# A change to a kernel

A Trainium2 kernel in raw Bass. Each change is traced through the code before it is run; then its result is given, and at the end why.

## The inputs

The reference program's inputs, by name, type and shape:

~~~text
x: float32 [8, 256, 128]
ctx_1024: float32 [8, 256, 128]
mask_Bx1xSxS2_ik1: int32 [8, 1, 256, 256]
L0_attn_w_qkv: float32 [384, 128]
L0_attn_w_out: float32 [128, 128]
L0_attn_fc_code: float32 [1, 16, 2, 8]
L0_xattn_igate_kernel: float32 [384, 4]
L0_xattn_igate_bias: float32 [4]
L0_xattn_fgate_kernel: float32 [384, 4]
L0_xattn_fgate_bias: float32 [4]
L0_xattn_rms_scale: float32 [32]
L0_ffn_W_fc: float32 [512, 128]
L0_ffn_ln_w: float32 [512]
L0_ffn_ln_b: float32 [512]
L0_ffn_W_proj: float32 [128, 512]
L1_attn_norm_w: float32 [128]
L1_attn_norm_b: float32 [128]
L1_attn_in_w: float32 [256, 128]
L1_attn_in_b: float32 [256]
L1_attn_conv_w: float32 [128, 1, 3]
L1_attn_conv_b: float32 [128]
L1_attn_dt_w: float32 [64, 128]
L1_attn_dt_b: float32 [64]
L1_attn_b_w: float32 [64, 128]
L1_attn_b_b: float32 [64]
L1_attn_c_w: float32 [64, 128]
L1_attn_c_b: float32 [64]
L1_attn_a_log: float32 [64]
L1_attn_d: float32 [128]
L1_attn_out_w: float32 [128, 192]
L1_attn_out_b: float32 [128]
L1_xattn_Wk: float32 [128, 128]
L1_xattn_bk: float32 [128]
L1_xattn_Wq: float32 [128, 128]
L1_xattn_bq: float32 [128]
L1_xattn_Wv: float32 [128, 128]
L1_xattn_bv: float32 [128]
L1_xattn_W1: float32 [128, 512]
L1_xattn_b1: float32 [512]
L1_xattn_W2: float32 [512, 128]
L1_xattn_b2: float32 [128]
L1_ffn_W_in: float32 [21840, 128]
L1_ffn_b_in: float32 [21840]
L1_ffn_W_out: float32 [128, 21840]
L2_attn_Wq: float32 [128, 128]
L2_attn_Wk: float32 [128, 128]
L2_attn_Wv: float32 [128, 128]
L2_attn_Wo: float32 [128, 128]
L2_xattn_Wv: float32 [8, 8]
L2_xattn_Wk: float32 [8, 8]
L2_xattn_Wq: float32 [8, 8]
L2_xattn_Wo: float32 [128, 128]
L2_xattn_bo: float32 [128]
L2_ffn_router_w: float32 [128, 8]
L2_ffn_router_b: float32 [8]
L2_ffn_sw1: float32 [128, 256]
L2_ffn_sb1: float32 [256]
L2_ffn_sw2: float32 [256, 128]
L2_ffn_sb2: float32 [128]
L2_ffn_rw1: float32 [8, 128, 256]
L2_ffn_rb1: float32 [8, 256]
L2_ffn_rw2: float32 [8, 256, 128]
L2_ffn_rb2: float32 [8, 128]
L3_attn_W_dq: float32 [32, 128]
L3_attn_W_uq: float32 [128, 32]
L3_attn_W_dkv: float32 [32, 128]
L3_attn_W_uk: float32 [128, 32]
L3_attn_W_uv: float32 [128, 32]
L3_attn_W_o: float32 [128, 128]
L3_xattn_Wq1: float32 [128, 128]
L3_xattn_Wk1: float32 [128, 128]
L3_xattn_Wv1: float32 [128, 128]
L3_xattn_Wq2: float32 [128, 128]
L3_xattn_Wk2: float32 [128, 128]
L3_xattn_Wv2: float32 [128, 128]
L3_xattn_fc1_w: float32 [128, 128]
L3_xattn_fc1_b: float32 [128]
L3_xattn_fc2_w: float32 [128, 128]
L3_xattn_fc2_b: float32 [128]
L3_xattn_ln1_g: float32 [128]
L3_xattn_ln1_b: float32 [128]
L3_xattn_ln2_g: float32 [128]
L3_xattn_ln2_b: float32 [128]
L3_xattn_ln3_g: float32 [128]
L3_xattn_ln3_b: float32 [128]
L3_ffn_w_ln1: float32 [128]
L3_ffn_Wq: float32 [128, 1024]
L3_ffn_Wkva: float32 [128, 48]
L3_ffn_Wkvb: float32 [16, 512]
L3_ffn_Wo: float32 [1024, 128]
L3_ffn_w_ln2: float32 [128]
L3_ffn_Wgate: float32 [128, 8]
L3_ffn_expert_bias: float32 [8]
L3_ffn_Wg: float32 [8, 128, 64]
L3_ffn_Wu: float32 [8, 128, 64]
L3_ffn_Wd: float32 [8, 64, 128]
L3_ffn_sWg: float32 [1, 128, 64]
L3_ffn_sWu: float32 [1, 128, 64]
L3_ffn_sWd: float32 [1, 64, 128]
~~~

## The kernel

This version passes the check below. Parts that the changes do not touch are left out, as marked.

~~~python
from contextlib import ExitStack
import numpy as np
import concourse.bass as bass
from concourse import mybir
F32 = mybir.dt.float32
BF16 = mybir.dt.bfloat16
I32 = mybir.dt.int32
U32 = mybir.dt.uint32
ALU = mybir.AluOpType
ACT = mybir.ActivationFunctionType
AX = mybir.AxisListType
P = 128
B = 8
T = 256
D = 128
NT = B * T // P
# ... lines 17 to 63 left out
        last = v.tensor_scalar(dst[:, j, :], tiles_of(g.x, t, j), g.moments[:, n, 0:1].rearrange("p n o -> p (n o)"),
                               g.rstd[:, n], ALU.subtract, ALU.mult)
# ... lines 66 to 68 left out
        last = v.bn_stats(g.x_stats[:, bass.ds(t * TILES + j, 1), :].rearrange("p n s -> p (n s)"), tiles_of(g.x, t, j))
# ... lines 70 to 209 left out
def layer0_mlstm(nc, g, w):
    NH, HD = 4, 32
    V1 = HD + 1
    WIDE = T + P
    ALL = NT * P
    I_AT = 32
    with ExitStack() as ctx:
# ... lines 217 to 227 left out
        decay = sb("decay", [P, SEQS, NH, WIDE])
        weight = sb("weight", [P, NH, WIDE])
# ... lines 230 to 252 left out
        turns = [slice(t * COLS, (t + 1) * COLS) for t in range(TURNS)]
# ... lines 254 to 265 left out
        def _(v):
# ... lines 267 to 274 left out
            for part in turns:
                last = v.tensor_tensor_scan(f_sum[:, part], STARTS, f_log[:, part], 0.0, ALU.mult, ALU.add)
            gate_step(last)
            gate_step(v.tensor_tensor(g_rows[:, :], g_rows[:, :], f_sum[:, :], ALU.subtract))
            for part in turns:
                last = v.tensor_tensor_scan(m_rows[:, part], FLOOR, g_rows[:, part], -1e30, ALU.add, ALU.max)
# ... lines 281 to 284 left out
            def mask(t, s):
                tiles = slice(s * HALVES, (s + 1) * HALVES)
# ... lines 287 to 291 left out
                v.tensor_tensor(decay[:, s, :, T:WIDE], ps_m[:, :, P:T], diagonal, ALU.add).then_inc(masked, 1)
            def turn(t, is_last):
                step = Chain(v, steps, t, 10)
                for s in range(SEQS):
                    n = t * SEQS + s
                    v.wait_ge(decay_ready, n + 1)
                    for pair in range(NH // 2):
# ... lines 299 to 301 left out
                        hh = slice(2 * pair, 2 * pair + 2)
                        v.scalar_tensor_tensor(weight[:, hh, :], ps_kq[:, hh, 0:WIDE], HD ** -0.5, decay[:, s, hh, :],
# ... lines 304 to 345 left out
        def _(pe):
# ... lines 347 to 361 left out
            for j in range(NT):
                for k, rows in enumerate((g_rows, least)):
                    last = pe.matmul(cols_ps[:, j, k, :], rows[:, j * P:(j + 1) * P], g.ident[0:NH, 0:NH],
# ... lines 365 to 373 left out
            def turn(t, is_last):
                pe.wait_ge(key_ready, t + 1)
                for s in range(SEQS):
                    n = t * SEQS + s
                    pe.wait_ge(weighted, n * 2)
                    for pair in range(NH // 2):
                        for half, part, at, queries in ((0, slice(0, T), 0, T), (1, slice(T, WIDE), P, P)):
                            for h in (2 * pair, 2 * pair + 1):
                                rows = slice(HD * h, HD * (h + 1))
                                last = pe.matmul(ps_kq[:, h, part], keyT[rows, s * T + half * P:s * T + (half + 1) * P],
                                                 queryT[rows, s * T + at:s * T + at + queries], start=True, stop=True)
# ... lines 385 to 391 left out
                    for h in range(NH):
# ... lines 393 to 395 left out
                        last = pe.matmul(out_of[:, 1, h, :], weight[:, h, T:WIDE], value(1), start=False, stop=True)
# ... lines 397 to 404 left out
        def _(a):
# ... lines 406 to 420 left out
            with a.Fori(0, TURNS) as t:
                for s in range(SEQS):
                    a.wait_ge(cols_ready, t * SEQS + s + 1)
                    a.wait_ge(masked, t * SEQS + s + 1)
                    for h in range(NH):
                        for half, part in enumerate((slice(0, T), slice(T, WIDE))):
                            last = a.activation(decay[:, s, h, part], decay[:, s, h, part], ACT.Exp,
# ... lines 428 to 431 left out
def layer0_ternary_ffn(nc, g, w):
    HID = 512
    CHUNKS = HID // P
    with ExitStack() as ctx:
# ... lines 436 to 441 left out
        hidden = sb("hidden", [P, NT, HID])
# ... lines 443 to 457 left out
        def _(v):
# ... lines 459 to 471 left out
            def take_hidden_stats(t):
                v.wait_ge(gelu_ready, t + 1)
                for j in range(TILES):
                    n = bass.ds(t * TILES + j, 1)
                    last = v.bn_stats(h_stats[:, n, :].rearrange("p o s -> p (o s)"),
                                      hidden[:, n, :].rearrange("p o h -> p (o h)"))
# ... lines 478 to 490 left out
            def normalise_hidden(t):
                for j in range(TILES):
                    n = bass.ds(t * TILES + j, 1)
                    h = hidden[:, n, :].rearrange("p o h -> p (o h)")
# ... lines 495 to 542 left out
        def _(a):
            with a.Fori(0, TURNS) as t:
# ... lines 545 to 548 left out
                a.activation(hidden[:, bass.ds(t * TILES, TILES), :], ps_h[:, :, :], ACT.Gelu).then_inc(gelu_ready, 1)
# ... lines 550 to 557 left out
def layer1_state_space(nc, g, w):
    S = 64
    PAD = T + 2
    with ExitStack() as ctx:
# ... lines 562 to 588 left out
        def _(v):
# ... lines 590 to 617 left out
            def turn(t, is_last):
# ... lines 619 to 632 left out
                for s in range(SEQS):
                    c = slice(s * T, (s + 1) * T)
# ... lines 635 to 649 left out
        def _(pe):
# ... lines 651 to 660 left out
            def turn(t, is_last):
# ... lines 662 to 671 left out
                for j in range(TILES):
                    c = slice(j * P, (j + 1) * P)
# ... lines 674 to 722 left out
def attention16(nc, g, w, name, tag, scale, from_x, causal, values_from_x=False, tail=None):
    NH, HD = 16, 8
    PIECES = 3
    PRODUCTS = ((0, 0), (1, 0), (2, 0), (0, 1), (1, 1), (0, 2))
    STEP = 8
    STACK = STEP * HD
    MAX_ROW = len(PRODUCTS)
    V1 = 32
    WIDE = T + P if causal else 2 * T
    PAIRS = NH // 2
    UNITS = B
# ... lines 734 to 739 left out
    RINGS, HELD, KEPT = 4, 4, 4
    STACK_DMAS = 2 * len(PRODUCTS) + 1
    with ExitStack() as ctx:
# ... lines 743 to 748 left out
        queries, keys = (sb(n, [P, RINGS, PAIRS, T], BF16) for n in ("queries", "keys"))
# ... lines 750 to 753 left out
        probs, sumsT = sb("probs", [P, HELD, 2, WIDE]), sb("sumsT", [P, 2, T])
# ... lines 755 to 757 left out
        ident16 = sb("ident16", [P, P], BF16)
        if causal:
            masks = sb("masks", [P, 4, P], BF16)
        else:
            mask_int = sb("mask_int", [P, 2, 2, HALVES, T], I32)
            masks = sb("masks", [P, RINGS, 2, HALVES, T], BF16)
# ... lines 764 to 767 left out
        constant_rows = [sem(f"constant_rows{ring}") for ring in range(RINGS)]
# ... lines 769 to 801 left out
        by_parts = lambda a: a.rearrange("p (j k) -> p j k", j=3)[:, 0::2, :]
        @block.sync
        def _(sp):
# ... lines 805 to 814 left out
            def stack(u):
                for which, dst in enumerate((queries, keys)):
                    sp.wait_ge(split, 2 * u + which + 1)
                    if which == 0:
                        if u >= RINGS:
                            sp.wait_ge(shifted, (u - RINGS + 1) * PAIRS)
                        sp.dma_start(queries[MAX_ROW::STEP, u % RINGS, :, :], zeros[:, :]).then_inc(stacked[u % 2], 16)
                    if which == 1 and u == 0:
                        continue
                    for slot, of in enumerate(PRODUCTS):
                        sp.dma_start(dst[slot::STEP, u % RINGS, :, :], pieces[:, which, of[which], :]).then_inc(stacked[u % 2], 16)
            def store_rows(u):
                sp.wait_ge(max_split, u + 1)
                for k in range(PIECES):
                    sp.dma_start(queries[MAX_ROW + STEP * k::STACK, u % RINGS, :, :], max_pieces[:, u % 2, k, :])\
# ... lines 830 to 832 left out
            for slot in slots:
                if norm_in(slot) is not None and not causal:
# ... lines 835 to 839 left out
                if v_in(slot) == 0:
                    for ring in range(1, RINGS):
                        set_constant_rows(ring)
        @block.gpsimd
        def _(pool):
# ... lines 845 to 848 left out
            pool.memset(max_keys[STACK:STACK + PIECES * PAIRS, :], 1.0).then_inc(max_keys_ready, 1)
            pool.wait_ge(max_keys_ready, 2)
            step = Chain(pool, pool_steps)
            def split_in_three(u, which):
                part = lambda k: pieces[:, which, k, :]
# ... lines 854 to 857 left out
                step(pool.tensor_copy(part(0), left))
                step(pool.tensor_tensor(left, left, part(0), ALU.subtract))
                step(pool.tensor_copy(part(1), left))
                pool.tensor_tensor(part(2), left, part(1), ALU.subtract).then_inc(split, 1)
            def make_masks(u):
                pool.wait_ge(mask_loaded[u % 2], (u // 2 + 1) * 32)
                if u >= RINGS:
                    pool.wait_ge(shifted, (u - RINGS + 1) * PAIRS)
                pool.tensor_scalar(masks[:, u % RINGS, :, :, :], mask_int[:, u % 2, :, :, :], 0.0, -1e20, ALU.is_equal, ALU.mult)\
                    .then_inc(mask_ready, 1)
            for slot in slots:
# ... lines 869 to 872 left out
                if v_in(slot) is not None and not causal:
                    make_masks(v_in(slot))
        @block.vector
        def _(v):
# ... lines 877 to 884 left out
            def take_maxima(r):
# ... lines 886 to 891 left out
                if causal:
                    v.tensor_reduce(peaks[:, 0, :], scores[:, :, 0:P], AX.X, ALU.max, negate=True)
                    last = v.tensor_reduce(peaks[:, 1, :], scores[:, :, P:WIDE], AX.X, ALU.max, negate=True)
# ... lines 895 to 898 left out
            def split_maxima(u):
                rows, left = ps_p[0:NH, 0:T], max_rest[:, u % 2, :]
                part = lambda k: max_pieces[:, u % 2, k, :]
# ... lines 902 to 904 left out
                step(v.tensor_copy(part(0), rows))
                v.tensor_tensor(left, rows, part(0), ALU.subtract).then_inc(maxima_taken, 1)
                v.wait_ge(maxima_taken, u + 1)
                step(v.tensor_copy(part(1), left))
                v.tensor_tensor(part(2), left, part(1), ALU.subtract).then_inc(max_split, 1)
# ... lines 910 to 920 left out
            def add(u):
                of = slice(u * HALVES, (u + 1) * HALVES)
# ... lines 923 to 936 left out
            v.tensor_copy(ident16[:, :], g.ident)
            if causal:
                for i, m in enumerate(causal):
                    last = v.tensor_copy(masks[:, i, :], w[m])
# ... lines 941 to 956 left out
            if tail == "mlp":
                for t in range(TURNS):
                    of = slice(t * TILES, (t + 1) * TILES)
# ... lines 960 to 969 left out
        def _(pe):
# ... lines 971 to 977 left out
            def take_sum_bank(kind, of):
                n = sum_uses.index((kind, of))
                if n >= 1:
                    before, which = sum_uses[n - 1]
                    pe.wait_ge(divided if before == "back" else sums_ready, which + 1)
# ... lines 983 to 996 left out
            def project_values(u):
                out = take_side_bank("v", u)
                src = xnT[:, :] if values_from_x else context_of(u)
                for half in range(HALVES):
                    at = slice(half * P, (half + 1) * P)
# ... lines 1002 to 1005 left out
            def stack_of(of, u, p, i, at, n):
                return of[STACK * i:STACK * (i + 1), u % RINGS, p, at:at + n]
            def score(r):
                u, p = divmod(r, PAIRS)
                if p == 0:
                    pe.wait_ge(stacked[u % 2], (u // 2 + 1) * STACK_DMAS * 16)
                    if u < RINGS:
                        pe.wait_ge(constant_rows[u], 48)
                if r >= 2:
                    pe.wait_ge(max_ready, r - 1)
                for half, out in enumerate((slice(0, P), slice(P, WIDE)) if causal else (slice(0, T), slice(T, WIDE))):
                    for i in range(2):
                        pe.matmul(ps_s[:, r % 2, i, out], stack_of(queries, u, p, i, half * P, P),
                                  stack_of(keys, u, p, i, 0, out.stop - out.start), start=half == 0, stop=False)
            def shift(r):
                u, p = divmod(r, PAIRS)
                if p == 0:
                    pe.wait_ge(rows_stored[u % 2], (u // 2 + 1) * PIECES * 16)
                if r >= 1:
                    pe.wait_ge(exped, r)
                for half, out in enumerate((slice(0, T), slice(T, WIDE))):
                    n = out.stop - out.start
                    for i in range(2):
                        pe.matmul(ps_z[:, i, out], stack_of(keys, u, p, i, half * P, P), stack_of(queries, u, p, i, T - n, n),
                                  start=half == 0, stop=False)
            def hide(banks, u, kind):
                for i in range(2):
                    if causal:
                        last = pe.matmul(by_parts(banks[:, i, 0:WIDE]), ident16[:, :], masks[:, 2 * kind:2 * kind + 2, :],
                                         start=False, stop=True)
                    else:
                        last = pe.matmul(banks[:, i, :], ident16[:, :], masks[:, u % RINGS, kind, :, :].rearrange("p j k -> p (j k)"),
                                         start=False, stop=True)
                return last
            def weigh(n):
                u, group = divmod(n, GROUPS)
                out = take_sum_bank("weigh", n)
                pe.wait_ge(exped, 2 * n + 2)
                if group == 0:
                    pe.wait_ge(v_taken, u + 1)
                for half, (a, at) in enumerate(((0, 0), (P if causal else 0, T))):
                    for i in range(SIDE):
                        r = 2 * n + i // 2
                        last = pe.matmul(out[V1 * i:V1 * (i + 1), a:T], v_ones[:, u % KEPT, half, SIDE * group + i, :],
                                         probs[:, r % HELD, i % 2, at:at + T - a], start=half == 0, stop=half == 1)
                last.then_inc(weighed, 1)
            def turn_maxima(u):
                out = take_side_bank("maxima", u)
                pe.wait_ge(max_ready, (u + 1) * PAIRS)
                for half in range(HALVES):
                    last = pe.matmul(out[0:NH, half * P:(half + 1) * P], minus_max[:, u % 2, half, :], g.ident, start=True, stop=True)
                last.then_inc(maxima_made, 1)
            def turn_back(n):
# ... lines 1059 to 1069 left out
            def project_out(u):
                out = take_side_bank("y", u)
                pe.wait_ge(mix_taken, u + 1)
                for half in range(HALVES):
                    at = slice(half * P, (half + 1) * P)
# ... lines 1075 to 1077 left out
            for slot in slots:
# ... lines 1079 to 1083 left out
                if not causal and unit_at(slot) is not None:
# ... lines 1085 to 1132 left out
        def _(a):
# ... lines 1134 to 1153 left out
            def take_probs(r):
# ... lines 1155 to 1157 left out
                a.activation(probs[:, r % HELD, :, :], ps_z[:, :, 0:WIDE], ACT.Exp, scale=scale).then_inc(exped, 1)
# ... lines 1159 to 1196 left out
def layer1_attention(nc, g, w):
    attention16(nc, g, w, "L1_xattn", "x1_", 1.0, from_x=True, causal=("mask0", "mask1", "mask0T", "mask1T"), tail="mlp")
def layer2_masked_attention(nc, g, w):
    attention16(nc, g, w, "L2_xattn", "x2_", D ** -0.5, from_x=False, causal=None, tail="linear")
def layer3_latent_attention(nc, g, w):
    with ExitStack() as ctx:
# ... lines 1203 to 1234 left out
        attention16(nc, g, weights, "L3_attn", "a3_", 8 ** -0.5, from_x=True, causal=("mask", "mask", "maskT", "maskT"),
                    values_from_x=True)
def layer2_attention(nc, g, w):
    SCALE = D ** -0.5
    WIDE = T + P
    with ExitStack() as ctx:
# ... lines 1241 to 1243 left out
        w_vo, ident16, mask16 = sb("w_vo", [P, D]), sb("ident16", [P, P], BF16), sb("mask16", [P, P], BF16)
        xn, xnT = sb("xn", [P, TILES, D]), sb("xnT", [P, COLS])
        qk, values = sb("qk", [P, 2, COLS]), sb("values", [P, TILES, D])
        minus_max, sums, inverse = sb("minus_max", [P, TILES]), sb("sums", [P, TILES]), sb("inverse", [P, TILES])
        probs, probsT = sb("probs", [P, TILES, T]), sb("probsT", [P, SEQS, WIDE])
# ... lines 1249 to 1256 left out
        def _(v):
            v.wait_ge(g.loaded["L2_attn"], 16)
            v.tensor_copy(ident16[:, :], g.ident)
# ... lines 1260 to 1289 left out
        def _(pe):
# ... lines 1291 to 1298 left out
            def turn(t, is_last):
# ... lines 1300 to 1309 left out
                for s in range(SEQS):
                    for half in range(HALVES):
# ... lines 1312 to 1314 left out
                        last = pe.matmul(ps_s[:, j, n - P:n], ident16[:, :], mask16[:, :], start=False, stop=True)
# ... lines 1316 to 1323 left out
                for s in range(SEQS):
# ... lines 1325 to 1327 left out
                    last = pe.matmul(ps_v[:, j + 1, :], probsT[:, s, T:WIDE], values[:, j + 1, :], start=False, stop=True)
# ... lines 1329 to 1334 left out
        def _(a):
# ... lines 1336 to 1338 left out
            def turn(t, is_last):
# ... lines 1340 to 1350 left out
                a.activation(probsT[:, :, :], ps_pT[:, :, 0:WIDE], ACT.Copy).then_inc(pT_ready, 1)
# ... lines 1352 to 1359 left out
        last = v.max(top[:, j, :], probs[:, j, 0:E])
# ... lines 1361 to 1364 left out
        last = v.match_replace(rest[:, j, :], top[:, j, :], probs[:, j, :], -2.0)
# ... lines 1366 to 1369 left out
def layer2_experts(nc, g, w):
    E, CH = 8, 2
    ITEMS = E + 1
    CHUNKS = ITEMS * CH
# ... lines 1374 to 1502 left out
def layer3_block(nc, g, w):
# ... lines 1504 to 1506 left out
    UNITS = B
    ITEMS = [(kind, u) for kind in (SELF, CROSS, MLP) for u in range(UNITS)]
    AGES = 4
    KEPT = 4
    SLOTS = range(len(ITEMS) + AGES - 1)
    with ExitStack() as ctx:
# ... lines 1513 to 1520 left out
        minus_max, sums, inverse = (sb(n, [P, UNITS * HALVES]) for n in ("minus_max", "sums", "inverse"))
# ... lines 1522 to 1535 left out
        tiles = lambda u: slice(u * HALVES, (u + 1) * HALVES)
        cols = lambda u: slice(u * T, (u + 1) * T)
# ... lines 1538 to 1551 left out
        def _(pool):
# ... lines 1553 to 1561 left out
            def make_mask(n):
# ... lines 1563 to 1569 left out
                if ITEMS[n][0] == SELF:
                    step(last)
                    last = pool.tensor_tensor(mask[:, i % 2, :, :], mask[:, i % 2, :, :],
                                              w["causal"].rearrange("p (j k) -> p j k", j=HALVES), ALU.add)
# ... lines 1574 to 1582 left out
        def _(v):
# ... lines 1584 to 1633 left out
            def layer_norm(n):
                kind, u = ITEMS[n]
                part = tokens[:, tiles(u), :]
# ... lines 1637 to 1641 left out
                step(v.tensor_tensor(part, part, spread(w["gains"][:, kind * D:(kind + 1) * D]), ALU.mult))
                last = v.tensor_tensor(part, part, spread(w["biases"][:, kind * D:(kind + 1) * D]), ALU.add)
                if kind != MLP:
                    last.then_inc(ready[kind + 1], 1)
                else:
                    step(last)
                    v.tensor_tensor(g.x[:, tiles(u), :], g.x[:, tiles(u), :], part, ALU.add).then_inc(x_added, 1)
# ... lines 1649 to 1679 left out
        def _(pe):
# ... lines 1681 to 1694 left out
            def project(n):
                kind, u = ITEMS[n]
                pe.wait_ge(tT_ready, n + 1)
                wait_for_first_bank(n)
                if att_no[n] >= 1:
                    pe.wait_ge(v_ready, att_no[n])
                keys_from = tokensT[:, n % 2, :] if kind == SELF else g.ctxT[:, cols(u)]
                pe.matmul(ps_a[:, 0:T], w["q%d" % kind], tokensT[:, n % 2, :], start=True, stop=True)
                pe.matmul(ps_a[:, T:2 * T], w["k%d" % kind], keys_from, start=True, stop=True)
                for half in range(HALVES):
                    at = slice(half * P, (half + 1) * P)
                    last = pe.matmul(ps_v[:, at], keys_from[:, at], w["v%d" % kind], start=True, stop=True)
                last.then_inc(qkv_made, 1)
# ... lines 1708 to 1732 left out
            def wait_for_sums_bank(n):
                i = z_uses.index(n)
                if i >= 1:
                    before = z_uses[i - 1]
                    if mlp_at(before) is not None:
                        pe.wait_ge(y_added, mlp_no[before] + 1)
                    else:
                        pe.wait_ge(attended, att_no[before] + 1)
# ... lines 1741 to 1755 left out
            def down(n):
# ... lines 1757 to 1759 left out
                for half in range(HALVES):
                    at = slice(half * P, (half + 1) * P)
# ... lines 1762 to 1764 left out
            for slot in SLOTS:
# ... lines 1766 to 1773 left out
                if attends_at(slot) is not None:
                    project(slot)
# ... lines 1776 to 1826 left out
TREES, FAN, DEPTH = 4, 4, 5
# ... lines 1828 to 1831 left out
ROW = 2 * FAN * D + FAN
def layer1_trees(nc, g, w):
    Q = HALVES * TREES
    UNITS = B
    CHUNKS = [max(n // P, 1) for n in WIDTHS]
# ... lines 1837 to 1840 left out
    KEPT = 5
    STEPS = range(UNITS + 1)
    with ExitStack() as ctx:
# ... lines 1844 to 1853 left out
        maskedT = sb("maskedT", [P, ALL, P])
        bias_rows, ones_rows = sb("bias_rows", [3, sum(WIDTHS)], BF16), sb("ones_rows", [3, P], BF16)
        bias_left, bias_part, kept = sb("bias_left", [3, sum(WIDTHS)]), sb("bias_part", [3, sum(WIDTHS)]), sb("kept", [3, 3])
        rows = sb("rows", [P, 2, HALVES, TREES, ROW])
        ps_t, ps_in, ps_d, ps_o = ps("ps_t", [P, 512]), ps("ps_in", [P, 3, 512]), ps("ps_d", [P, 4, D]), ps("ps_o", [P, LOW, 4, D])
        (xn_ready, xT_made, xnT_ready, in_made, act_ready, masked, mT_made, mT_ready, index_ready, dots_ready,
         low_ready, scaled, dense_summed, summed, dense_added, stats_taken, steps) = (
            sem(n) for n in ("xn_ready", "xT_made", "xnT_ready", "in_made", "act_ready", "masked", "mT_made", "mT_ready",
                             "index_ready", "dots_ready", "low_ready", "scaled", "dense_summed", "summed", "dense_added",
                             "stats_taken", "steps"))
        added = [sem(f"added{low}") for low in range(LOW)]
        gathered = g.gathered
        may_gather, bias_ready = sem("may_gather"), sem("bias_ready")
        block = ctx.enter_context(nc.Block())
        spread = lambda a, n: a.rearrange("p (q o) -> p q o", o=1).broadcast_to([P, Q, n])
        level_at = [2 * 512 + sum(WIDTHS[:d]) for d in range(DENSE - 1)] + [0]
        ps_flat = ps_in[:, :, :].rearrange("p b n -> p (b n)")
        chunks = [(d, ROWS[d], c * P) for d in (3, 2, 1, 0) for c in range(CHUNKS[d])]
        order_at = {}
        for h in STEPS:
            for low, u in ((0, h), (1, h - 1)):
                for j in range(HALVES):
                    if 0 <= u < UNITS:
                        order_at[low, u, j] = len(order_at)
        pointed = {}
        for h in range(-2, UNITS):
            for j in range(HALVES):
                if h >= 0:
                    pointed[1, h, j] = len(pointed)
            if h + 2 < UNITS:
                pointed[0, h + 2, 0] = len(pointed)
        trees_of = lambda j: slice(j * TREES, (j + 1) * TREES)
        tiles_in = lambda u: slice(u * HALVES, (u + 1) * HALVES)
        flat_act = lambda d, u, j: act[d][:, u % 2, trees_of(j), :, :].rearrange("p q c f -> p (q c f)")
        gathered_in = lambda u, j: gathered[u % 2 * HALVES + j]
        @block.gpsimd
        def _(pool):
            def gather(low, u):
                for j in range(HALVES):
                    pool.wait_ge(index_ready, pointed[low, u, j if low else 0] + 1)
                    pool.sem_inc(may_gather, 1)
                    before = (0, u, j) if low else (1, u - 2, j)
                    if before in order_at:
                        pool.wait_ge(summed, order_at[before] + 1)
                        pool.sem_inc(may_gather, 1)
                    for tree in range(TREES):
                        pool.indirect_dma_start(
                            rows[:, u % 2, j, tree, :], None, g.tree_table,
                            bass.IndirectOffsetOnAxis(index[:, u % 2, low, j * TREES + tree:j * TREES + tree + 1], 0),
                        ).then_inc(gathered_in(u, j), 16)
            gather(0, 0)
            gather(0, 1)
            for h in range(UNITS):
                gather(1, h)
                if 2 <= h + 1 < UNITS:
                    gather(0, h + 1)
        @block.vector
        def _(v):
            step = Chain(v, steps)
            def descend(values, u, q=slice(0, Q), first=False):
                n = q.stop - q.start
                at = node[:, u % 2, q]
                to_children = peak[:, q].rearrange("p (q o) -> p q o", o=1).broadcast_to([P, n, FAN])
                ranks = w["ranks"].rearrange("p (q f) -> p q f", f=FAN)[:, 0:n, :]
                step(v.tensor_reduce(peak[:, q], values, AX.X, ALU.max))
                step(v.tensor_tensor(rank_of[:, q, :], values, to_children, ALU.is_equal))
                step(v.tensor_tensor(rank_of[:, q, :], rank_of[:, q, :], ranks, ALU.mult))
                if first:
                    v.memset(at, float(FAN))
                else:
                    v.tensor_scalar(at, at, float(FAN), float(FAN), ALU.mult, ALU.add)
                step(v.tensor_reduce(peak[:, q], rank_of[:, q, :], AX.X, ALU.max))
                return v.tensor_tensor(at, at, peak[:, q], ALU.subtract)
            def prepare(u):
                for j in range(HALVES):
                    n = u * HALVES + j
# ... lines 1930 to 1945 left out
            def point(low, u, q):
                first = w["first_row"][:, low * TILES * TREES + q.start:low * TILES * TREES + q.stop]
                v.tensor_tensor(index[:, u % 2, low, q], node[:, u % 2, q], first, ALU.add).then_inc(index_ready, 1)
            def descend_dense(u):
# ... lines 1950 to 1977 left out
                point(0, u, slice(0, Q))
            def dots(low, u, j):
                v.wait_ge(gathered_in(u, j), (u // 2 * LOW + low + 1) * TREES * 16)
                sums = low_act[:, u % 2, trees_of(j), :]
                for k in range(TREES * FAN):
                    tree, f = divmod(k, FAN)
                    row = rows[:, u % 2, j, tree, f * D:(f + 1) * D]
                    last = v.tensor_tensor_reduce(row, row, xn[:, u % KEPT, j, :], 1.0, 0.0,
                                                  ALU.mult, ALU.add, low_act[:, u % 2, j * TREES + tree, f:f + 1])
                step(last)
                v.tensor_tensor(sums, sums, rows[:, u % 2, j, :, 2 * OUT:ROW], ALU.add).then_inc(dots_ready, 1)
# ... lines 1989 to 1996 left out
            def add_low(low, u):
                v.wait_ge(summed, order_at[low, u, HALVES - 1] + 1)
                v.wait_ge(dense_added, u + 1)
                if low > 0:
                    v.wait_ge(added[0], u + 1)
                v.tensor_tensor(g.x[:, tiles_in(u), :], g.x[:, tiles_in(u), :], ps_o[:, low, 0:HALVES, :], ALU.add)\
                    .then_inc(added[low], 1)
            def finish(u):
                add_low(1, u)
                v.wait_ge(added[1], u + 1)
                for n in range(u * HALVES, (u + 1) * HALVES):
                    last = v.bn_stats(g.x_stats[:, n, :], g.x[:, n, :])
                last.then_inc(stats_taken, 1)
            prepare(0)
            v.wait_ge(g.loaded["L1_ffn"], 16)
            split_bias()
            for u in range(1, 3):
                prepare(u)
            for u in range(2):
                descend_dense(u)
            add_dense(0)
            for h in STEPS:
                here_now, before, ahead = h < UNITS, 0 <= h - 1, h + 3 < UNITS
                if ahead:
                    prepare(h + 3)
                if here_now:
                    dots(0, h, 0)
                if before:
                    add_low(0, h - 1)
                if here_now:
                    dots(0, h, 1)
                if h >= 2:
                    finish(h - 2)
                if here_now:
                    go_down(h, 0)
                if before:
                    dots(1, h - 1, 0)
                if here_now:
                    go_down(h, 1)
                if before:
                    dots(1, h - 1, 1)
                if h + 2 < UNITS:
                    descend_dense(h + 2)
                if h + 1 < UNITS:
                    add_dense(h + 1)
            finish(UNITS - 1)
            v.wait_ge(stats_taken, UNITS)
        @block.tensor
        def _(pe):
            pe.wait_ge(g.loaded["L1_ffn"], 16)
            def transpose_x(u):
                pe.wait_ge(xn_ready, u + 1)
                if u > 0:
                    pe.wait_ge(xnT_ready, u)
                for j in range(HALVES):
                    last = pe.transpose(ps_t[:, j * P:(j + 1) * P], xn[:, u % KEPT, j, :], g.ident)
                last.then_inc(xT_made, 1)
            def project(u, j):
                pe.wait_ge(act_ready, u * HALVES + j)
                if j == 0:
                    pe.wait_ge(xnT_ready, u + 1)
                    if u >= 2:
                        pe.wait_ge(mT_ready, (u - 1) * HALVES)
                x = xnT[:, j * P:(j + 1) * P]
                parts = ((0, 512), (512, 512), (1024, sum(WIDTHS[:3])))
                for at, n in parts:
                    pe.matmul(ps_flat[:, at:at + n], x, w["in"][:, at:at + n], start=True, stop=False)
                pe.wait_ge(bias_ready, 1)
                for at, n in parts:
                    last = pe.matmul(ps_flat[:, at:at + n], ones_rows[:, :], bias_rows[:, at:at + n], start=False, stop=True)
                last.then_inc(in_made, 1)
# ... lines 2068 to 2084 left out
            def sum_low(low, u, j):
                pe.wait_ge(scaled, order_at[low, u, j] + 1)
                if u > 0 and j == 0:
                    pe.wait_ge(added[low], u)
                for k in range(TREES * FAN):
                    tree, f = divmod(k, FAN)
                    last = pe.matmul(ps_o[:, low, j, :], g.ident, rows[:, u % 2, j, tree, OUT + f * D:OUT + (f + 1) * D],
                                     start=k == 0, stop=k == TREES * FAN - 1)
                last.then_inc(summed, 1)
            for u in range(2):
                transpose_x(u)
                for j in range(HALVES):
                    project(u, j)
            transpose_x(2)
            for j in range(HALVES):
                turn_masked(0, j)
                sum_dense(0, j)
            for j in range(HALVES):
                project(2, j)
            for h in STEPS:
                here_now, before, ahead, next_too = h < UNITS, 0 <= h - 1, h + 3 < UNITS, h + 1 < UNITS
                if next_too:
                    turn_masked(h + 1, 0)
                if ahead:
                    transpose_x(h + 3)
                if next_too:
                    turn_masked(h + 1, 1)
                    sum_dense(h + 1, 0)
                if here_now:
                    sum_low(0, h, 0)
                if next_too:
                    sum_dense(h + 1, 1)
                if ahead:
                    project(h + 3, 0)
                if here_now:
                    sum_low(0, h, 1)
                if before:
                    sum_low(1, h - 1, 0)
                if ahead:
                    project(h + 3, 1)
                if before:
                    sum_low(1, h - 1, 1)
        @block.scalar
        def _(a):
            def take_xT(u):
                a.wait_ge(xT_made, u + 1)
                if u > 0:
                    a.wait_ge(in_made, u * HALVES)
                a.activation(xnT[:, :], ps_t[:, 0:T], ACT.Copy).then_inc(xnT_ready, 1)
            def activate(u, j):
                a.wait_ge(in_made, u * HALVES + j + 1)
                for d in range(DENSE):
                    last = a.activation(flat_act(d, u, j), ps_flat[:, level_at[d]:level_at[d] + WIDTHS[d]], ACT.Gelu)
                last.then_inc(act_ready, 1)
            def take_masked(u, j):
                a.wait_ge(mT_made, u * HALVES + j + 1)
                a.wait_ge(dense_summed, u * HALVES + j)
                full = CHUNKS[3] + CHUNKS[2]
                a.activation(maskedT[:, 0:full, :].rearrange("p c n -> p (c n)"), ps_flat[:, 0:full * P], ACT.Copy)
                for i in range(full, ALL):
                    k = chunks[i][1]
                    last = a.activation(maskedT[0:k, i, :], ps_flat[0:k, i * P:(i + 1) * P], ACT.Copy)
                last.then_inc(mT_ready, 1)
            def gelu_low(low, u, j):
                part = low_act[:, u % 2, trees_of(j), :]
                a.wait_ge(dots_ready, order_at[low, u, j] + 1)
                a.activation(part, part, ACT.Gelu).then_inc(low_ready, 1)
            def scale_rows(low, u, j):
                a.wait_ge(low_ready, order_at[low, u, j] + 1)
                for k in range(TREES * FAN):
                    tree, f = divmod(k, FAN)
                    row = rows[:, u % 2, j, tree, OUT + f * D:OUT + (f + 1) * D]
                    last = a.activation(row, row, ACT.Copy, scale=low_act[:, u % 2, j * TREES + tree, f:f + 1])
                last.then_inc(scaled, 1)
            for u in range(2):
                take_xT(u)
                for j in range(HALVES):
                    activate(u, j)
            take_xT(2)
            for j in range(HALVES):
                take_masked(0, j)
            for j in range(HALVES):
                activate(2, j)
            for h in STEPS:
                here_now, before, ahead, next_too = h < UNITS, 0 <= h - 1, h + 3 < UNITS, h + 1 < UNITS
                if next_too:
                    take_masked(h + 1, 0)
                if here_now:
                    gelu_low(0, h, 0)
                    scale_rows(0, h, 0)
                    gelu_low(0, h, 1)
                if next_too:
                    take_masked(h + 1, 1)
                if ahead:
                    take_xT(h + 3)
                if here_now:
                    scale_rows(0, h, 1)
                if before:
                    gelu_low(1, h - 1, 0)
                    scale_rows(1, h - 1, 0)
                if ahead:
                    activate(h + 3, 0)
                if before:
                    gelu_low(1, h - 1, 1)
                    scale_rows(1, h - 1, 1)
                if ahead:
                    activate(h + 3, 1)
def layer3_rotary(nc, g, w, hid, hid_stats):
    NH, PLAIN, HD, LATENTS = 16, 32, 64, 16
    PAIRS = NH // 2
    WIDE = T + P
    UNITS = B
    ALL = UNITS * PAIRS
    SIDE = 4
    MAX_ROW = LATENTS
    LAG, AHEAD = 3, 4
    BEHIND = PAIRS + LAG
    FIRST, LAST = -9, ALL + BEHIND + PAIRS + 1
    RINGS, HELD = 3, 4
    with ExitStack() as ctx:
        sb = lambda n, s, d=F32: ctx.enter_context(nc.sbuf_tensor("r3_" + n, s, d))
        ps = lambda n, s, d=F32: ctx.enter_context(nc.psum_tensor("r3_" + n, s, d))
        sem = lambda n: g.semaphore(nc, ctx, "r3_" + n)
        halves16 = sb("halves16", [P, 5 * P], BF16)
        w_q, w_vo = sb("w_q", [P, NH, HD]), sb("w_vo", [P, 2, D])
        power, rms, exponent, factor = (sb(n, [P, NT]) for n in ("power", "rms", "exponent", "factor"))
        scaled, featuresT = sb("scaled", [P, HALVES, D]), sb("featuresT", [P, 2, T])
        keys, k_swapped = sb("keys", [P, RINGS, T]), sb("k_swapped", [P, T])
        queries, q_swapped = sb("queries", [P, RINGS, PAIRS, T]), sb("q_swapped", [P, 2, T])
        latents = sb("latents", [P, RINGS, HALVES, PLAIN])
        minus_max, max_rows = sb("minus_max", [P, 2, HALVES, NH]), sb("max_rows", [NH, 2, T])
        probs, sumsT = sb("probs", [P, HELD, 2, WIDE]), sb("sumsT", [P, 2, T])
# ... lines 2217 to 2254 left out
        by_parts = lambda a: a.rearrange("p (j k) -> p j k", j=3)[:, 0::2, :]
# ... lines 2256 to 2259 left out
        def _(sp):
            for u in range(UNITS):
                sp.wait_ge(rows_copied, u + 1)
                for of_pair in range(2):
                    row = MAX_ROW + HD * of_pair
                    sp.dma_start(queries[row:row + 1, u % RINGS, :, :],
                                 max_rows[PAIRS * of_pair:PAIRS * (of_pair + 1), u % 2, :]).then_inc(rows_stored, 16)
        @block.gpsimd
        def _(pool):
# ... lines 2269 to 2277 left out
            for slot in slots:
# ... lines 2279 to 2284 left out
                if u is not None:
                    pool.wait_ge(taken("keys", u), projection_at["keys", u] // 2 + 1)
                    step(pool.tensor_tensor(k_swapped[:, :], k_swapped[:, :], w["sin_k"], ALU.mult))
                    pool.tensor_tensor(keys[:, u % RINGS, :], keys[:, u % RINGS, :], k_swapped[:, :], ALU.add).then_inc(keys_turned, 1)
                r = pair_at(slot + AHEAD)
                if r is not None:
                    pool.wait_ge(taken("queries", r), projection_at["queries", r] // 2 + 1)
                    part, dst = q_swapped[:, r % 2, :], queries[:, r // PAIRS % RINGS, r % PAIRS, :]
                    step(pool.tensor_tensor(part, part, w["sin_q"], ALU.mult))
                    pool.tensor_tensor(dst, dst, part, ALU.add).then_inc(queries_turned, 1)
                u = y_in(slot - BEHIND - 1)
                if u is not None:
                    of = slice(u * HALVES, (u + 1) * HALVES)
# ... lines 2298 to 2301 left out
        def _(v):
# ... lines 2303 to 2319 left out
            def rotate_keys(u):
# ... lines 2321 to 2323 left out
                if u >= RINGS:
                    v.wait_ge(shifted, (u - RINGS + 1) * PAIRS)
                v.scalar_tensor_tensor(keys[:, u % RINGS, :], src, w["k_one"], w["cos_k"], ALU.add, ALU.mult)
                v.stream_shuffle(k_swapped[:, :], src, SWAP).then_inc(taken("keys", u), 1)
            def rotate_queries(r):
# ... lines 2329 to 2333 left out
                if u >= RINGS:
                    v.wait_ge(shifted, r - RINGS * PAIRS + 1)
                v.tensor_tensor(queries[:, u % RINGS, r % PAIRS, :], src, w["cos_q"], ALU.mult)
                v.stream_shuffle(q_swapped[:, r % 2, :], src, SWAP).then_inc(taken("queries", r), 1)
            def take_maxima(r):
# ... lines 2339 to 2344 left out
                v.tensor_reduce(peaks[:, 1, :], ps_s[:, :, P:WIDE], AX.X, ALU.max, negate=True).then_inc(max_ready, 1)
# ... lines 2346 to 2358 left out
            def add_attention(u):
                of = slice(u * HALVES, (u + 1) * HALVES)
# ... lines 2361 to 2389 left out
        def _(pe):
            pe.wait_ge(g.loaded["L3_ffn"], 16)
            for j in range(4):
                rows = slice(PLAIN * j, PLAIN * (j + 1))
                for c in range(NH // 4):
                    h = 4 * c + j
                    last = pe.matmul(ps_o[:, h * LATENTS:(h + 1) * LATENTS], w["q_plainT"][rows, c * P:(c + 1) * P],
                                     w["kvbT"][rows, c * LATENTS:(c + 1) * LATENTS], start=True, stop=True)
                last.then_inc(w_made, 1)
                pe.wait_ge(w_made, j + 1)
            for c in range(4):
                rows = slice(HD * (c % 2), HD * (c % 2 + 1))
                pe.matmul(ps_b[rows, c // 2 * D:(c // 2 + 1) * D], w["kvb_blocks"][:, c * HD:(c + 1) * HD],
# ... lines 2403 to 2437 left out
            def score(r):
# ... lines 2439 to 2443 left out
                for out, q, n in ((slice(0, P), 0, P), (slice(P, WIDE), P, T)):
                    for i in range(2):
                        rows = slice(HD * i, HD * (i + 1))
                        pe.matmul(ps_s[:, i, out], queries[rows, u % RINGS, p, q:q + P], keys[rows, u % RINGS, 0:n],
                                  start=q == 0, stop=False)
            def shift(r):
# ... lines 2450 to 2454 left out
                for out, k, q in ((slice(0, T), 0, 0), (slice(T, WIDE), P, P)):
                    for i in range(2):
                        rows = slice(HD * i, HD * (i + 1))
                        pe.matmul(ps_z[:, i, out], keys[rows, u % RINGS, k:k + P], queries[rows, u % RINGS, p, q:T],
                                  start=q == 0, stop=False)
            def hide(banks, kind):
                for part in range(2):
                    at, skip, n = PARTS[kind][part]
                    for i in range(2):
                        rows = slice(HD * i, HD * (i + 1))
                        mask = halves16[rows, at:at + n].rearrange("p (o k) -> p o k", o=1).broadcast_to([HD, 2, n])
                        last = pe.matmul(by_parts(banks[:, i, 0:WIDE])[:, :, skip:skip + n], halves16[rows, part * P:(part + 1) * P], mask,
                                         start=False, stop=part == 1)
                return last
            def weigh(n):
# ... lines 2470 to 2474 left out
                for half, (a, at) in enumerate(((0, 0), (P, T))):
                    for i in range(SIDE):
                        r = 2 * n + i // 2
                        last = pe.matmul(ps_o[PLAIN * i:PLAIN * (i + 1), a:T], latents[:, u % RINGS, half, :],
# ... lines 2479 to 2534 left out
        def _(a):
# ... lines 2536 to 2543 left out
            def take_latents(u):
# ... lines 2545 to 2547 left out
                if u >= RINGS:
                    a.wait_ge(weighed, (u - RINGS + 1) * (NH // SIDE))
                a.activation(latents[:, u % RINGS, :, 0:LATENTS],
# ... lines 2551 to 2559 left out
            def take_probs(r):
# ... lines 2561 to 2563 left out
                a.activation(probs[:, r % HELD, :, :], ps_z[:, :, 0:WIDE], ACT.Exp).then_inc(exped, 1)
# ... lines 2565 to 2588 left out
def layer3_routed(nc, g, w, hid, hid_stats):
    E, HIDDEN, CHUNKS = 8, 64, 5
    ALL = E * HIDDEN
    WIDTH = (E + 1) * HIDDEN
    with ExitStack() as ctx:
# ... lines 2594 to 2603 left out
        hidden, hiddenT = sb("hidden", [P, 2, WIDTH]), sb("hiddenT", [P, CHUNKS, P])
# ... lines 2605 to 2635 left out
        def _(v):
# ... lines 2637 to 2670 left out
            def multiply(n):
# ... lines 2672 to 2674 left out
                v.tensor_tensor(hidden[:, n % 2, ALL:WIDTH], gate[:, n % 2, ALL:WIDTH], ps_sh[:, HIDDEN:2 * HIDDEN], ALU.mult)\
# ... lines 2676 to 2678 left out
                v.tensor_tensor(hidden[:, n % 2, 0:ALL], weighted[:, n % 2, :], ps_u[:, n % 2, :], ALU.mult).then_inc(hidden_ready, 1)
# ... lines 2680 to 2689 left out
        def _(pe):
# ... lines 2691 to 2715 left out
            def down(n):
# ... lines 2717 to 2720 left out
                for c in range(CHUNKS):
                    rows = min(P, WIDTH - c * P)
                    last = pe.transpose(ps_t[0:rows, c // 4, c % 4 * P:(c % 4 + 1) * P], hidden[:, n % 2, c * P:c * P + rows], g.ident)
                last.then_inc(hT_made, 1)
            def sum_experts(n):
# ... lines 2726 to 2729 left out
                for c in range(CHUNKS):
                    rows = min(P, WIDTH - c * P)
                    last = pe.matmul(ps_y[:, 0:D], hiddenT[0:rows, c, :], w["down"][0:rows, c * P:(c + 1) * P],
# ... lines 2733 to 2783 left out
def layouts(a):
    f = np.float32
    col = lambda x: np.asarray(x).reshape(-1, P).T
    row = lambda x: np.broadcast_to(np.asarray(x).reshape(1, -1), (P, np.asarray(x).size))
# ... lines 2788 to 2819 left out
    one = lambda name: a[name].reshape(-1, 1)
# ... lines 2821 to 2852 left out
    causal = k_i <= q_i
    out["L2_attn"] = {
        "wq": a["L2_attn_Wq"], "wk": a["L2_attn_Wk"], "wvT": a["L2_attn_Wv"].T, "wo": a["L2_attn_Wo"], "mask": hide(causal),
    }
    out["L3_attn"] = {
# ... lines 2858 to 2860 left out
        "mask": hide(causal), "maskT": hide(causal.T),
# ... lines 2862 to 2873 left out
    out["L3_xattn"] = {
# ... lines 2875 to 2878 left out
        "key_index": row(key_index.astype(f)), "causal": late.reshape(P, 2 * T),
# ... lines 2880 to 2885 left out
    for d in (3, 2, 1, 0):
        m = level(w_out, d)
        for c in range(0, len(m), P):
            part = np.zeros((P, D), f)
            part[:len(m[c:c + P])] = m[c:c + P]
            outs.append(part)
# ... lines 2892 to 2910 left out
    eye, hidden = np.eye(P, dtype=f), hide(causal)
    halves = np.concatenate([twice(m) for m in (eye[0:64], eye[64:], hidden[0:64], hidden[64:, 64:], hidden.T[0:64, 0:64], hidden.T[64:])], axis=1)
# ... lines 2913 to 2935 left out
    where, cols, at = {}, [], 0
# ... lines 2937 to 2980 left out
        tiles, g.loaded, weights = {}, {}, {}
# ... lines 2982 to 3037 left out
~~~

## The check

Each version is built for the chip and then run in the instruction-level simulator with its race detector on. The run must end, and the outputs must be finite and agree with the reference within bounds. A version can fail by a data race, a semaphore race, a deadlock, NaN or inf, wrong values, a read of memory that it has not written, or a refusal by the build. The simulator fills memory that was never written with NaN and refuses most reads of bytes that still belong to an earlier tile.

## Change 1, to the kernel above

~~~diff
--- before.py
+++ after.py
@@ -1029,13 +1029,14 @@
                         pe.matmul(ps_z[:, i, out], stack_of(keys, u, p, i, half * P, P), stack_of(queries, u, p, i, T - n, n),
                                   start=half == 0, stop=False)
             def hide(banks, u, kind):
-                for i in range(2):
-                    if causal:
-                        last = pe.matmul(by_parts(banks[:, i, 0:WIDE]), ident16[:, :], masks[:, 2 * kind:2 * kind + 2, :],
-                                         start=False, stop=True)
-                    else:
-                        last = pe.matmul(banks[:, i, :], ident16[:, :], masks[:, u % RINGS, kind, :, :].rearrange("p j k -> p (j k)"),
-                                         start=False, stop=True)
+                for part in range(2):
+                    for i in range(2):
+                        rows = slice(STACK * (i ^ part), STACK * ((i ^ part) + 1))
+                        if causal:
+                            out, hidden = by_parts(banks[:, i, 0:WIDE]), masks[rows, 2 * kind:2 * kind + 2, :]
+                        else:
+                            out, hidden = banks[:, i, :], masks[rows, u % RINGS, kind, :, :].rearrange("p j k -> p (j k)")
+                        last = pe.matmul(out, ident16[rows, :], hidden, start=False, stop=part == 1)
                 return last
             def weigh(n):
                 u, group = divmod(n, GROUPS)
~~~

### Trace

1. The diff has one hunk, inside `hide` of `attention16`.
- The loop `for i in range(2)` becomes `for part in range(2)` around `for i in range(2)`, so one call issues four matmuls instead of two.
- New `rows = slice(STACK * (i ^ part), STACK * ((i ^ part) + 1))` cuts the contraction into 64-partition halves.
- `out, hidden` name the output `banks[:, i, ...]` (`ps_s` or `ps_z`) and the sliced `masks`.
- The matmul takes `ident16[rows, :]`, and `stop` becomes `part == 1`.
- No semaphore, buffer or wait is added or removed.

2. Row ranges. `STEP = 8`, `HD = 8`, so `STACK = 64`. The four trips are:
- (part 0, i 0): rows 0:64, output `banks[:, 0]`.
- (part 0, i 1): `0 ^ 1` gives rows 64:128, output `banks[:, 1]`.
- (part 1, i 0): rows 64:128, output `banks[:, 0]`.
- (part 1, i 1): rows 0:64, output `banks[:, 1]`.
Each output therefore receives both halves once.

3. Are the values right? A matmul gives `lhsT.T @ rhs`. `ident16[0:64, :]` is [64, 128] and contributes mask rows 0..63 to output partitions 0..63, with zeros elsewhere. `ident16[64:128, :]` contributes rows 64..127. Their sum is the full mask, as the old single product gave. The order of the halves does not change that sum. Values close, provided both writes land.

4. Operand legality. Both operands start at partition 0 or both at 64, and both are BF16. Causal: `masks[rows, 2 * kind:2 * kind + 2, :]` is [64, 2, 128], and `by_parts(banks[:, i, 0:384])` splits 384 into three parts of 128 and takes parts 0 and 2, giving [128, 2, 128]. Non-causal: `masks[rows, u % RINGS, kind, :, :]` is [64, 2, 256], flattened to 512 columns, which is one bank of fp32. Shapes match. `ident16` is declared [P, P] and written whole by `v.tensor_copy(ident16[:, :], g.ident)`; the masks are likewise filled on all partitions by `masks[:, i, :]` or by `make_masks`. No new byte is read.

5. Accumulation bits. `score` uses `start=half == 0`. Causal: half 0 writes columns 0:128 with start, half 1 writes 128:384 without. All 384 columns then have the bit set, and the four `hide` matmuls with `start=False` add. `shift` covers 0:256 and then 256:384 in the same way. Non-causal writes 0:256 and then 256:512. `stop` moving to part 1 has no observable effect on hardware by the Trainium skill's PSUM page. This closes.

6. Completion signal. `return last` now hands back (part 1, i 1), and the caller's increment is in left-out lines. The skill's TensorE page states that matmuls start and end in program order, so an increment on the last one still covers the earlier three. The reader side closes.

7. Which bank holds which output? `ps_s[:, r % 2, i, out]` and `ps_z[:, i, out]` are indexed by `i`; their declarations are left out. Non-causal `banks[:, i, :]` receives 512 columns, a complete 2 KiB bank. In the causal case the slice `0:WIDE` points to a wider inner dimension. Either way, the writes for one `i` share a bank, including all four quadrants, since the output covers 128 partitions.

8. Which row tiles write each bank? Before the change:
- `score` and `shift` use `stack_of(..., i, ...)`, which is rows `STACK * i` to `STACK * (i + 1)`. Bank 0 gets row tile 0 only, and bank 1 gets row tile 64 only.
- The old `hide` contracted all 128 rows, which occupies both row groups, so it could not run beside a half-array matmul.
After the change, with 64-row contraction:
- bank 0: row tile 0 from `score`, row tile 0 from (0, 0), then row tile 64 from (1, 0).
- bank 1: row tile 64 from `score`, row tile 64 from (0, 1), then row tile 0 from (1, 1).
Each bank now receives writes from two different row tiles.

9. Are those two writes ordered? The skill's PSUM page says different row tiles may not access one bank at the same time, that the ISA does not prevent it, and that software must synchronise them; such pairs raise `PSUM_COLLISION`. Between (0, 0) and (1, 0) stands only the matmul (0, 1), with no `wait_ge`. Between (0, 1) and (1, 1) stands only (1, 0), again with no wait.

10. Does the intervening matmul close it? (0, 1) and (1, 0) both use row tile 64, so (1, 0) presumably streams after (0, 1), which started after (0, 0). With equal column counts (256 causal, 512 otherwise) the overlap might be short or absent in time. That is a timing argument across tiles, not a synchronisation: the skill puts row tiles about 4 ns apart and running concurrently, and its promise of in-order start and end does not say that one row tile's PSUM writes have finished before another's begin.

11. How does the same file treat this hazard? In `layer3_rotary`, `ps_o[:, h * LATENTS:...]` is written from rows `PLAIN * j`, and each row tile is followed by `last.then_inc(w_made, 1)` and `pe.wait_ge(w_made, j + 1)` before the next row tile touches `ps_o`. Its own `hide` takes `rows = slice(HD * i, HD * (i + 1))` for both parts, with `halves16` storing both halves on each row range, so bank `i` keeps row tile `i`. Both constructions keep different row tiles apart in a bank. The new `i ^ part` does the opposite and has no wait.

12. Neighbouring reuse. After (1, 1) a next `score` or `shift` into a reused bank is preceded by `max_ready` or `exped` waits, which come from readers after the bank is finished. Those waits order the outer uses but not the four matmuls within one call. Every causal and non-causal call meets the pair, from the first unit on.

13. Weighing. Values, shapes, bits and initialisation close. The fault left is two unsynchronised TensorE writes from row tiles 0 and 64 into one PSUM bank and quadrant, present in each call. Its form is an access conflict, met before any wrong value would be compared. The remaining doubt is whether the detector accepts the in-between same-tile matmul as ordering. The forecast is a data race of the PSUM bank kind.

Verdict before the run: it fails with a data race (chance of passing: 17 in 100).

### Result

The version failed with a data race.

~~~text
PsumBankConflict: PSUM bank conflict (core 0): PE WRITE(x1_ps_s) and the earlier PE WRITE(x1_ps_s) both use PSUM bank 0, partitions 0-31, and nothing orders them: the earlier instruction is PE instruction #570 and engine PE is only synchronized with PE instructions through #561. PSUM collision: two Tensor Engine matmuls from different row tiles (stationary operands at SBUF partitions 0 and 64, tiling mode 64x128) write the same PSUM bank quadrant (partitions 0-127 and 0-127) without ordering. The PE array runs different row tiles of one tiling mode concurrently; on trn2 this is NRT error 1004 (PSUM_COLLISION) at 4 or more fp32 columns per matmul and silently wrong sums at 1-2 columns.
Prior Instruction I-3277 :  PE Matmult out=[dt.float32@x1_ps_s_set:[[2048, 128], [256, 2], [1, 128]]] in=[dt.bfloat16@x1_masks_set:[[512, 64], [1, 256]], dt.bfloat16@x1_ident16_set:[[128, 64], [1, 128]]] start_tensor_calc=False stop_tensor_calc=False tile_size=(64, 128) tile_position=(0, 0) 
Current Instruction I-3279 :  PE Matmult out=[dt.float32@x1_ps_s_set:[[2048, 128], [256, 2], [1, 128]]] in=[dt.bfloat16@x1_masks_set+32768:[[512, 64], [1, 256]], dt.bfloat16@x1_ident16_set+8192:[[128, 64], [1, 128]]] start_tensor_calc=False stop_tensor_calc=True tile_size=(64, 128) tile_position=(64, 0) 
~~~

## Trying a fix

Steps 8 to 10 found this: instruction I-3277 is trip (0, 0), at SBUF partition 0, and I-3279, PE #570, is trip (1, 0), at partition 64. Both write bank 0 of x1_ps_s, while PE is synchronized only through #561. A completion wait between the parts is needed.

~~~diff
--- before.py
+++ after.py
@@ -767,4 +767,5 @@
             sem(n) for n in ("const_ready", "cleared", "max_keys_ready", "ones_ready"))
         constant_rows = [sem(f"constant_rows{ring}") for ring in range(RINGS)]
+        half_hidden = sem("half_hidden")
         xn_ready, xT_made, q_made, k_made, v_made, split = (
             sem(n) for n in ("xn_ready", "xT_made", "q_made", "k_made", "v_made", "split"))
@@ -1029,5 +1030,7 @@
                         pe.matmul(ps_z[:, i, out], stack_of(keys, u, p, i, half * P, P), stack_of(queries, u, p, i, T - n, n),
                                   start=half == 0, stop=False)
+            hide_calls = []
             def hide(banks, u, kind):
+                hide_calls.append(kind)
                 for part in range(2):
                     for i in range(2):
@@ -1038,4 +1041,7 @@
                             out, hidden = banks[:, i, :], masks[rows, u % RINGS, kind, :, :].rearrange("p j k -> p (j k)")
                         last = pe.matmul(out, ident16[rows, :], hidden, start=False, stop=part == 1)
+                    if part == 0:
+                        last.then_inc(half_hidden, 1)
+                        pe.wait_ge(half_hidden, len(hide_calls))
                 return last
             def weigh(n):
~~~

Trip (0, 1) completes after (0, 0) and the preceding products, so waiting for its increment orders both bank crossings, in ps_s and ps_z alike. Each call adds one increment and waits for exactly that count, before the next call adds another, so no deadlock or semaphore race should follow. The later reuse waits remain. The remaining risk is one more semaphore per attention, allocated and recycled by left-out code. Chance of passing: 89 in 100.

The patched version passed the check.

The run confirms that a completion wait between the two parts orders both bank crossings; it was not run on a chip. The cause's "I-3279, PE #570" is wrong: #570 belongs to the earlier I-3277. The patch cures the fault in both branches and keeps the split. It gives up overlap between part 0 and part 1, while the two row tiles within a part may still overlap.

## Why change 1 failed

The PSUM page of the Trainium skill decides it: different row tiles may not access one bank at the same time, and software must synchronise them. Before the change, one matmul per `i` over all 128 rows left no pair of half-array tiles inside `hide`, and `score` and `shift` kept row tile `STACK * i` to bank `i`.

A chip is exposed too. The skill measured error 1004 at 4 or more fp32 columns, and these matmuls write 256. Whether this exact spacing collides on silicon was not run. The non-causal branch had the same pattern; its failure was not run.

The trace in hindsight. The forecast was right. Steps 8 and 9 decided it, and both hold.

The result settles step 10's doubt: the matmul between does not count as ordering. It also supports step 7's reading of the bank. The output's partition step of 2048 fp32 matches 2 × 2 × 512, one 512-column bank per `i`.

Step 7 lacked the declarations of `ps_s` and `ps_z`. Steps 6 and 12 rested on left-out callers and readers. The patched version passed with step 11's remedy, an increment and a wait between row tiles, which fits the reading that only this order was missing.

To carry over. When matmuls over part of the rows write one PSUM bank, as after a split of a full-height matmul into contraction halves, list the row tile and the quadrants of every write to that bank. Look for a wait on completion between writes from different row tiles of one tiling mode that share a quadrant; TensorE program order is not one.
